# A change to a kernel

A Trainium2 kernel in raw Bass. Each change is traced through the code before it is run; then its result is given, and at the end why.

## The inputs

From the reference program:

~~~python
kernel_name = 'mk_vit_tower_d2_tok_img256_r4_d0c51f'
~~~

The reference program's inputs, by name, type and shape:

~~~text
x: float32 [64, 64, 64, 3]
L0_tok_fc0_w: float32 [3, 64]
L0_tok_fc0_b: float32 [64]
L0_tok_w1r: float32 [4, 64, 64, 16, 16]
L0_tok_w1i: float32 [4, 64, 64, 16, 16]
L0_tok_w2r: float32 [4, 64, 64, 16, 16]
L0_tok_w2i: float32 [4, 64, 64, 16, 16]
L0_tok_pw_w: float32 [4, 64, 64]
L0_tok_pw_b: float32 [4, 64]
L0_tok_gamma: float32 [4, 64]
L0_tok_beta: float32 [4, 64]
L0_tok_fc1_w: float32 [64, 128]
L0_tok_fc1_b: float32 [128]
L0_tok_fc2_w: float32 [128, 1]
L0_tok_fc2_b: float32 [1]
L0_attn_t: float32 [4]
L0_attn_w_qkv: float32 [64, 384]
L0_attn_mem_kv: float32 [2, 4, 32, 4]
L0_attn_w_out: float32 [128, 64]
L0_attn_b_out: float32 [64]
L0_attn_g_out: float32 [64]
L0_attn_g_pre: float32 [64]
L0_ffn_Wg: float32 [8, 64]
L0_ffn_bg: float32 [8]
L0_ffn_W1: float32 [8, 256, 64]
L0_ffn_b1: float32 [8, 256]
L0_ffn_W2: float32 [8, 64, 256]
L0_ffn_b2: float32 [8, 64]
L1_attn_Wq: float32 [64, 64]
L1_attn_bq: float32 [64]
L1_attn_Wk: float32 [64, 64]
L1_attn_bk: float32 [64]
L1_attn_Wv: float32 [64, 64]
L1_attn_bv: float32 [64]
L1_attn_Wo: float32 [64, 64]
L1_attn_bo: float32 [64]
L1_ffn_gate_w: float32 [64, 16]
L1_ffn_gate_b: float32 [16]
L1_ffn_w1: float32 [16, 64, 128]
L1_ffn_b1: float32 [16, 128]
L1_ffn_w2: float32 [16, 128, 64]
L1_ffn_b2: float32 [16, 64]
L1_ffn_gamma: float32 [64]
L1_ffn_beta: float32 [64]
~~~

## The kernel

This version passes the check below. Parts that the changes do not touch are left out, as marked.

~~~python
from contextlib import ExitStack
import numpy as np
import concourse.bass as bass
from concourse import mybir
F32 = mybir.dt.float32
F16 = mybir.dt.float16
ACT = mybir.ActivationFunctionType
ALU = mybir.AluOpType
AX = mybir.AxisListType
P = 128
C = 64
S = 64
PX = S * S
M1, M2 = 16, 16
K1 = 2 * M1
L = 4
CH = 4
NCH = K1 // CH
MC = CH * M2
Q = 4
GI = 2 * Q
BK = 512
EPS = 1e-5
ENGINES = 5
NU = 2 * NCH
ACC = P + 4 * NU + 1
def dft_constants():
# ... lines 28 to 41 left out
    part = np.stack([np.stack([cs, sn], 1), np.stack([sn, -cs], 1)], 0)
# ... lines 43 to 45 left out
    hc, hs = np.cos(h_ang).reshape(2, 32, K1), np.sin(h_ang).reshape(2, 32, K1)
# ... lines 47 to 51 left out
    dc = np.zeros((1, 4 * 2 * K1))
    dc[0, 0] = dc[0, K1] = 1
# ... lines 54 to 65 left out
def tower_layout(x, fc0_w, fc0_b, w1r, w1i, w2r, w2i, pw_w):
    x, fc0_w, fc0_b, pw_w, w1r, w1i, w2r, w2i = (
        np.asarray(t) for t in (x, fc0_w, fc0_b, pw_w, w1r, w1i, w2r, w2i))
    B = x.shape[0]
# ... lines 70 to 89 left out
def build(nc, d, B, out):
    NP, NG = B // 2, B // GI
    MB = 16
    NB = B // MB
    with ExitStack() as ctx:
        def sem(name):
# ... lines 96 to 102 stand in the diff
        ident = sb("ident", [P, P])
        fwq = sb("fwq", [P, 4 * M2])
        ghq = sb("ghq", [P, 8 * K1])
# ... lines 106 to 121 stand in the diff
        bn = sb("bn", [P, 32])
        acc = sb("acc", [P, ACC])
        acc_w = sb("acc_w", [P, ACC])
# ... lines 125 to 132 stand in the diff
        fc1 = sb("fc1", [P, P])
# ... lines 134 to 140 stand in the diff
            assert off + n <= ARENA, (off, shape)
            v = arena[0:parts, off:off + n]
            if len(shape) == 2:
                v = v.rearrange("p (a b) -> p a b", a=shape[0])
            if len(shape) == 3:
                v = v.rearrange("p (a b c) -> p a b c", a=shape[0], b=shape[1])
            if len(shape) == 4:
                v = v.rearrange("p (a b c e) -> p a b c e", a=shape[0], b=shape[1], c=shape[2])
            return v
        banks = ctx.enter_context(nc.psum_tensor("bank", [P, 8, BK], F32))
        bank = [banks[:, i, :] for i in range(8)]
        phase_done = sem("phase_done")
        zeroed = sem("zeroed")
        waited = {e.engine: sem(f"waited_{n}") for n, e in (
            ("sync", nc.sync), ("tensor", nc.tensor), ("scalar", nc.scalar), ("vector", nc.vector), ("gpsimd", nc.gpsimd))}
# ... lines 156 to 168 left out
        fc0_done, fc0_first, fc0_second = sem("fc0_done"), sem("fc0_first"), sem("fc0_second")
        spec0_stored = [sem("spec0_stored_first"), sem("spec0_stored_others")]
        pw0_copied = sem("pw0_copied")
        gram_done, gram_step = sem("gram_done"), sem("gram_step")
        even_loaded, even_step, even_stored = sem("even_loaded"), sem("even_step"), sem("even_stored")
        S0 = 2 * MC * C
# ... lines 175 to 177 left out
        S0 += 768 * NQ + 2048
        v0 = at(S0, B, K1)
        S0 += B * K1
        f0m = at(S0, 4, P)
# ... lines 182 to 189 stand in the diff
        def sync_spectrum0(sp):
            sp.dma_start(g0, d["c_g0"]).then_inc(x0_loaded[0], 16)
            for j, (a, b) in enumerate(X0_LOADS):
# ... lines 193 to 205 stand in the diff
                pe.wait_ge(x0_loaded[x0_load_of[i]], X0_COUNT[x0_load_of[i]])
                if i > 0:
# ... lines 208 to 214 left out
            def cols0(i):
# ... lines 216 to 218 left out
                for k in range(4):
                    part, wh = k // 2, k % 2
# ... lines 221 to 248 left out
                if (i, 1) in ROUND_AT:
                    channels0(ROUND_AT[i, 1])
            for r in range(LAST, 4 * NB):
                channels0(r)
# ... lines 253 to 272 stand in the diff
            def cols_out(i):
                dve.wait_ge(cols0_done, i + 1)
                dve.tensor_copy(v0[:, 8 * i:8 * i + 8, :].rearrange("p b k -> p (b k)"), bank[2 + i % 2][:, 0:256]).then_inc(cols0_copied, 1)
            def rows_out(i):
# ... lines 277 to 279 left out
                dve.tensor_copy(z0[i % 2][0:96], banks[0:96, 0:2, :].rearrange("p a (b x) -> p (a b) x", b=2)
                                ).then_inc(rows0_copied, 1)
            def channels_out(r):
                dve.wait_ge(fc0_done, 2 * r + 1)
# ... lines 284 to 291 stand in the diff
                if (i, 0) in ROUND_AT:
                    channels_out(ROUND_AT[i, 0])
# ... lines 294 to 299 left out
            dve.wait_ge(gram_done, 1)
            for u in range(2):
                half_p = slice(u * C, (u + 1) * C)
                dve.tensor_copy(wx[half_p, :], bank[0][half_p, u * C:(u + 1) * C]).then_inc(pw0_copied, 1)
                dve.tensor_copy(wxd[:, u * C:(u + 1) * C], bank[0][0:3, 0:C]).then_inc(pw0_copied, 1)
# ... lines 305 to 318 stand in the diff
        N_CONST = 16 * (5 + 2 + 12 + 3 + 3)
        def scalar_spectrum0(act):
            act.dma_start(f0c, d["c_f0"]).then_inc(cols_loaded, 16)
            for u in range(2):
                act.dma_start(z0[u][96:97], d["c_dc"].rearrange("a (q x) -> a q x", q=1).to_broadcast([1, 4, 256])
# ... lines 324 to 330 stand in the diff
            for u in range(2):
                act.dma_start(fb2[u * C:(u + 1) * C, :], d["c_fb2"]).then_inc(const_loaded, 16)
            act.wait_ge(zeroed, 2)
            for u in range(2):
                half_p = slice(u * C, (u + 1) * C)
                act.dma_start(fc0b[half_p, :], d["fc0_b"].rearrange("(c a) -> c a", a=1)).then_inc(const_loaded, 16)
                act.dma_start(fc0t[half_p, C * u:C * u + 3], d["fc0_t"]).then_inc(const_loaded, 16)
                act.dma_start(pw[half_p, u * C:(u + 1) * C], d["pw_t"][0]).then_inc(const_loaded, 16)
                act.dma_start(wst[half_p, :], d["pw_t"][0]).then_inc(const_loaded, 16)
# ... lines 340 to 344 left out
            for r in range(4 * NB):
                act.wait_ge(fc0_done, 2 * r + 2)
# ... lines 347 to 357 stand in the diff
                cols = slice(k * EV * C, (k + 1) * EV * C)
                if n > 0:
                    pool.wait_ge(even_stored, 16 * n)
                pool.dma_start(ev_w, d["w_modes"][l, 0, :, k * EV:(k + 1) * EV].rearrange("p m o -> p (m o)")).then_inc(even_loaded, 16)
                pool.dma_start(ev_t, d["w_turned"][l, :, k * EV:(k + 1) * EV].rearrange("p m o -> p (m o)")).then_inc(even_loaded, 16)
                a = C if k * EV == M1 else 0
                pool.wait_ge(even_loaded, 32 * n + 32)
                pool.tensor_scalar(ev_w[:, a:], ev_w[:, a:], 0.5, None, ALU.mult).then_inc(even_step, 1)
                pool.tensor_scalar(ev_t, ev_t, sign[:], None, ALU.mult).then_inc(even_step, 1)
                pool.wait_ge(even_step, 3 * n + 2)
                pool.tensor_tensor(ev_w[:, a:], ev_w[:, a:], ev_t[:, a:], ALU.add).then_inc(even_step, 1)
                pool.wait_ge(even_step, 3 * n + 3)
                pool.dma_start(w_even[l, :, cols], ev_w).then_inc(even_stored, 16)
# ... lines 371 to 378 stand in the diff
            pool.memset(ones[:], 1.0).then_inc(zeroed, 1)
            pool.wait_ge(zeroed, 6)
            pool.memset(sign[0:C, :], 0.5).then_inc(zeroed, 1)
            pool.wait_ge(zeroed, 7)
            pool.memset(sign[C:P, :], -0.5).then_inc(zeroed, 1)
            pool.wait_ge(zeroed, 8)
# ... lines 385 to 394 left out
        prod_done, prod_copied, crossed, s_squared = sem("prod_done"), sem("prod_copied"), sem("crossed"), sem("s_squared")
        mix_open, mix_done, mixed_turned = sem("mix_open"), sem("mix_done"), sem("mixed_turned")
        mixed_stored = [sem("mixed_stored_even"), sem("mixed_stored_odd")]
        bn_step, bn_sum, bn_root = sem("bn_step"), sem("bn_sum"), sem("bn_root")
        HB = C // 2
        W_AT = 0
        S_AT = W_AT + 3 * MC * C
        R_AT = S_AT + 3 * B * MC
# ... lines 403 to 420 stand in the diff
            return l * (S_USES[c % 3] * 16) + (c // 3 * 16 + 16)
        def load_weights(sp, l, c):
            sp.dma_start(w_sb[c % 3], d["w_modes"][l, c]).then_inc(w_loaded[c % 3], 16)
        def load_modes(sp, l, c):
            sp.dma_start(w_sb[0][:, K1:], d["w_modes"][l, c, :, K1:]).then_inc(w_loaded[0], 16)
        def load_even(sp, l):
            sp.dma_start(w_sb[0][:, 0:K1].rearrange("p m o -> p (m o)"), w_even[l]).then_inc(w_loaded[0], 16)
        def sync_mix(sp, l, first, final=False):
# ... lines 429 to 436 left out
            def store(c):
                sp.wait_ge(mixed_turned, (l * NCH + c) * 4 + 4)
                sp.sem_inc(waited[sp.engine], 1)
                for t in range(4):
                    row = t % 2 * C + t // 2 * HB
# ... lines 442 to 471 left out
        def tensor_mix(pe, l):
            def product(n):
                c, v = n // 2, n % 2
                if v == 0:
                    pe.wait_ge(real_down, l * NCH + c + 1)
                    pe.wait_ge(imag_up, l * NCH + c + 1)
# ... lines 478 to 481 left out
                if n > 1:
                    pe.wait_ge(mixed_turned, (l * NU + n - 1) * 2)
                    pe.sem_inc(waited[pe.engine], 1)
                z = both(c)
# ... lines 486 to 521 stand in the diff
                                    mm.then_inc(mix_open, 1)
                mm.then_inc(mix_done, 1)
            product(0)
            for n in range(NU):
# ... lines 526 to 528 left out
            pe.wait_ge(bn_step, l * BN_STEPS + 4)
            pe.sem_inc(waited[pe.engine], 1)
            pe.matmul(bank[0][:, 0:2], half[:], bn[:, 8:10], start=True, stop=True).then_inc(bn_sum, 1)
        def scalar_mix(act, l, first):
            def rotate(c):
                act.wait_ge(s_loaded[c % 3], s_count(l, c))
                act.sem_inc(waited[act.engine], 1)
# ... lines 536 to 562 stand in the diff
            act.sem_inc(waited[act.engine], 1)
            act.activation(bn[:, 14:15], bn[:, 13:14], ACT.Sqrt).then_inc(bn_root, 1)
        BN_STEPS = 12
        def vector_mix(dve, l, first):
            def rotate(c):
                dve.wait_ge(s_loaded[c % 3], s_count(l, c))
                dve.sem_inc(waited[dve.engine], 1)
# ... lines 570 to 605 stand in the diff
            base = l * BN_STEPS
            dve.wait_ge(layer_loaded, l * 96 + 96)
            dve.wait_ge(crossed, (l * NU + NU) * 2)
            dve.sem_inc(waited[dve.engine], 1)
            dve.tensor_tensor(acc_p[:], acc[:], acc_w[:], ALU.mult).then_inc(bn_step, 1)
            dve.scalar_tensor_tensor(out=bn[:, 9:10], in0=dc[:, 1:2], scalar=0.5, in1=dc[:, 0:1], op0=ALU.mult, op1=ALU.add).then_inc(bn_step, 1)
            dve.wait_ge(bn_step, base + 2)
            dve.tensor_reduce(bn[:, 8:9], acc_p[:], AX.X, ALU.add).then_inc(bn_step, 1)
# ... lines 614 to 630 left out
        NS = 4
# ... lines 632 to 636 left out
        next_done, evicted, squared = sem("next_done"), sem("evicted"), sem("squared")
        px_turned = sem("px_turned")
        wdft_done, wdft_turned, hdft_done, hdft_turned = (
            sem("wdft_done"), sem("wdft_turned"), sem("hdft_done"), sem("hdft_turned"))
        spec_stored = sem("spec_stored")
        grp = [at(u * PX, M2, GI, HB) for u in range(2)]
        a2 = [at(2 * PX + u * PX // 2, C, 2, M1) for u in range(2)]
        F_AT = 3 * PX
        pb = [at(F_AT + k * PX, 2, PX // 2) for k in (2, 0, 3, 1)]
        F_AT += NS * PX
        hT = [at(F_AT + u * PX, 2, HB, 2, 32) for u in range(2)]
        F_AT += 2 * PX
# ... lines 649 to 657 stand in the diff
        QUAD = [slice(32 * i, 32 * i + 32) for i in range(4)]
        chunk = lambda p, T: pb[p % NS][:, :, T * BK:(T + 1) * BK]
        slot = lambda s: banks[:, 2 * s:2 * s + 2, :]
        def load_group(sp, l, g, cs):
            if g > 1:
                sp.wait_ge(rows_done, (l * NP + (g - 1) * Q) * 2)
# ... lines 664 to 699 left out
        def turn_rows(dve, l, p, hc, s):
# ... lines 701 to 703 left out
            dve.transpose(a2[p % 2].rearrange("p (v c) a m -> p v (c a m)", v=2)[:, :, hc * 512:(hc + 1) * 512],
                          slot(s)).then_inc(rows_turned, 1)
        def add_p(dve, l, p, T, s):
            if T == 0:
                dve.wait_ge(p_loaded[p % NS], l * (USES * 16) + (USES * 16 + p // NS * 16 + 16))
                dve.sem_inc(waited[dve.engine], 1)
# ... lines 710 to 716 stand in the diff
                sp.sem_inc(spec_stored, 16)
            def store(p):
                sp.wait_ge(evicted, (l * NP + p) * 4 + 4)
                sp.sem_inc(waited[sp.engine], 1)
                for i in range(2):
                    sp.dma_start(y_dram[p].rearrange("(v c) (i x) -> i c v x", v=2, i=2)[i], pb[p % NS][CHAN[i]]).then_inc(p_stored[p % NS], 16)
# ... lines 723 to 728 stand in the diff
                else:
                    load_pair(sp, l, p)
# ... lines 731 to 738 stand in the diff
                    load_piece(sp, l, n)
                if n > 1 and (n - 2) % Q == Q - 1:
                    store_spectra((n - 2) // Q)
                if n == NP - 2:
                    load_modes(sp, l + 1, 0)
                    if first:
                        sp.wait_ge(even_stored, 16 * N_EVEN * L)
# ... lines 746 to 760 left out
            sp.wait_ge(spec_stored, l * (NG * 16) + (NG * 16 + 16))
            sp.sem_inc(waited[sp.engine], 1)
        def tensor_fuse(pe, l, first):
# ... lines 764 to 770 stand in the diff
                n = l * NP + p
                if T == 0:
                    pe.wait_ge(rows_turned, n * 2 + 2)
                    if p > 0:
# ... lines 775 to 786 stand in the diff
                    for i in range(2):
                        for v in range(2):
                            mm = pe.matmul(bank[2 * Y_SLOT[T] + i][CHAN[v], :], wx[CHAN[i], :], pb[p % NS][CHAN[i], v, T * BK:(T + 1) * BK],
                                           start=False, stop=True, tile_position=(i * C, v * C))
                mm.then_inc(y_done, 1)
            def next_of(p, T):
                n = l * NP + p
                if p == 0 and T == 0:
                    pe.wait_ge(pw_loaded, l * 32 + 32)
                    pe.sem_inc(waited[pe.engine], 1)
                pe.wait_ge(h_made, n * 4 + T + 1)
# ... lines 798 to 807 stand in the diff
                        mm = pe.matmul(bank[2 * NEXT_SLOT[T] + v][CHAN[i], :], wst[CHAN[v], :], pb[p % NS][CHAN[v], i, T * BK:(T + 1) * BK],
                                       start=True, stop=True, tile_position=(v * C, i * C))
                mm.then_inc(next_done, 1)
            def w_dft(p, i):
# ... lines 812 to 819 stand in the diff
                        for c in range(4):
                            mm = pe.matmul(bank[4 + g][QUAD[c], 0:256], fwq[QUAD[g], s * 32:(s + 1) * 32],
                                           hT[p % 2][QUAD[g], i, :, s, c * CQ:(c + 1) * CQ],
                                           start=(s == 0), stop=(s == 1), tile_position=(32 * g, 32 * c))
                mm.then_inc(wdft_done, 1)
# ... lines 825 to 832 stand in the diff
                    for j in range(4):
                        ro, v = j // 2, j % 2
                        col = (k * 2 + ro) * K1
                        for c in range(4):
                            mm = pe.matmul(bank[4 + c][QUAD[j], 256:512], ghq[QUAD[c], col:col + K1],
                                           t1[p % 2][QUAD[c], hh * 2 + v, :, :, ri * M2:(ri + 1) * M2],
                                           start=(k == 0), stop=(k == 3), tile_position=(32 * c, 32 * j))
# ... lines 840 to 871 stand in the diff
                if first:
                    act.wait_ge(y_done, n * 4 + T + 1)
                    act.activation(chunk(p, T), slot(Y_SLOT[T]), ACT.Gelu, bias=shift[:], scale=scale[:]).then_inc(h_made, 1)
                else:
                    act.wait_ge(y_added, n * 4 + T + 1)
                    act.activation(chunk(p, T), chunk(p, T), ACT.Gelu, bias=shift[:], scale=scale[:]).then_inc(h_made, 1)
            def evict(p, T):
                n = l * NP + p
                act.wait_ge(px_turned, n * 4 + T + 1)
# ... lines 881 to 903 stand in the diff
            def add(p, T):
                if not first:
                    add_p(dve, l, p, T, Y_SLOT[T])
            def px_turn(p, T):
                n = l * NP + p
                dve.wait_ge(h_made, n * 4 + T + 1)
                if T == 0 and p > 1:
                    dve.wait_ge(wdft_done, n * 2 - 2)
                dve.transpose(hT[p % 2].rearrange("p i h s c -> p i (h s c)")[:, :, T * BK:(T + 1) * BK], chunk(p, T)).then_inc(px_turned, 1)
            def w_turn(p, i):
# ... lines 914 to 917 left out
                dve.transpose(t1[p % 2][:, :, i].rearrange("p g c k -> p g (c k)"),
                              banks[:, 4:8, 0:256].rearrange("p g (h c) -> p g c h", c=CQ)).then_inc(wdft_turned, 1)
            def h_turn(p):
                g, q = p // Q, p % Q
                dve.wait_ge(hdft_done, l * NP + p + 1)
# ... lines 923 to 929 stand in the diff
            for n in range(NP + 2):
                now, before, after = n < NP, 0 < n <= NP, n + 1 < NP
# ... lines 932 to 960 stand in the diff
            gpsimd_negate(pool, l + 1)
            if first:
# ... lines 963 to 965 left out
                pool.wait_ge(even_stored, 16 * N_EVEN * L)
# ... lines 967 to 992 left out
        def tensor_last(pe):
# ... lines 994 to 1002 left out
            def y_of(p, T):
                if T == 0:
                    pe.wait_ge(rows_turned, R + p * 2 + 2)
                    if p > 0:
                        pe.wait_ge(y_added, A + p * 4)
                if T == 1:
                    pe.wait_ge(y_added, A + p * 4 + 1)
                if T > 1:
                    if p < NP - 1:
                        pe.wait_ge(rows_turned, R + p * 2 + 1 + T)
                    else:
                        pe.wait_ge(y_added, A + p * 4 + T)
                spectral(pe, p, T, 0, True).then_inc(y_done, 1)
            def first(k, i):
# ... lines 1017 to 1026 left out
            def second(k):
# ... lines 1028 to 1032 left out
                for j in range(4):
                    i, v = j // 2, j % 2
                    mm = pe.matmul(bank[6 + g % 2][32 * j:32 * j + 32, :], win[:, 31 - w:63 - w],
                                   gb[(2 * k + i) % NB_G][:, v * BK:(v + 1) * BK], start=(w == 0), stop=(w == 15),
                                   tile_position=(0, 32 * j))
# ... lines 1038 to 1041 left out
            for n in range(NP + 1):
                now, before, after = n < NP, n > 0, n + 1 < NP
# ... lines 1044 to 1071 left out
        def scalar_last(act):
            A = (L - 1) * NP * 4
            def gelu(p, T):
                act.wait_ge(y_added, A + p * 4 + T + 1)
                act.activation(chunk(p, T), chunk(p, T), ACT.Gelu, bias=shift[:], scale=scale[:]).then_inc(h_made, 1)
# ... lines 1077 to 1175 left out
        def sync_load_weights(sp):
            load = lambda dst, src: sp.dma_start(dst, src).then_inc(tail_loaded, 16)
            row = lambda name: d[name].rearrange("(a c) -> a c", a=1)
# ... lines 1179 to 1211 left out
        def vector_norm(dve, k, src, dst, after=None):
# ... lines 1213 to 1228 left out
            def scale(h):
# ... lines 1230 to 1247 left out
        RMS, NRMS = steps("square", "sumsq", "root", "floor", "inverse", "scale")
# ... lines 1249 to 1511 left out
        comb_dram = [nc.dram_tensor(f"comb{m}", [(E0, E1)[m], TG * BK], F32, kind="Internal").ap() for m in range(2)]
# ... lines 1513 to 1539 left out
        def sync_comb(sp, m):
# ... lines 1541 to 1545 left out
            def load(g):
# ... lines 1547 to 1549 left out
                for h in range(2):
                    part = slice(h * pairs // 2, (h + 1) * pairs // 2)
# ... lines 1552 to 1563 left out
        def vector_ones(dve, keep):
            def after(h):
# ... lines 1566 to 1636 left out
        def tensor_experts(pe, m):
# ... lines 1638 to 1649 left out
            def second(i):
# ... lines 1651 to 1654 left out
                for a in range(2):
                    mm = pe.matmul(bank[6 + G % 2][a * C:(a + 1) * C, :], w2[m][:, (i % ST // H * 2 + a) * H + i % H, :],
                                   hid[n % 4][:, a * BK:(a + 1) * BK], start=(i % ST == 0), stop=(a == 1 and i % ST == ST - 1),
                                   tile_position=(0, a * C))
                mm.then_inc(ex_used, 1)
            def bias(G):
                pe.matmul(bank[6 + G % 2][0:C, :], b2[m], combT[0:E, G, :], start=False, stop=True,
                          tile_position=(0, 0)).then_inc(y_sum, 1)
# ... lines 1663 to 1747 left out
        def tensor_self(pe):
            def project(g):
                u = g % 2
                for j in range(2):
                    pe.matmul(lane_bank[u][1][PAR[j], :], selfw[C:P, j * C:(j + 1) * C], xT2[C:P, g, :], start=True, stop=True,
                              tile_position=(C, j * C))
# ... lines 1754 to 2085 left out
    B = x.shape[0]
# ... lines 2087 to 2090 left out
~~~

## The check

Each version is built for the chip and then run in the instruction-level simulator with its race detector on. The run must end, and the outputs must be finite and agree with the reference within bounds. A version can fail by a data race, a semaphore race, a deadlock, NaN or inf, wrong values, a read of memory that it has not written, or a refusal by the build. The simulator fills memory that was never written with NaN and refuses most reads of bytes that still belong to an earlier tile.

## Change 1, to the kernel above

~~~diff
--- before.py
+++ after.py
@@ -96,7 +96,7 @@
             return ctx.enter_context(nc.semaphore(name))
         def sb(name, shape):
             return ctx.enter_context(nc.sbuf_tensor(name, shape, F32))
-        spec_in = nc.dram_tensor("spec_in", [NCH, P, B, MC], F32, kind="Internal").ap()
+        spec_in = nc.dram_tensor("spec_in", [NCH, P, NG, MC * GI], F32, kind="Internal").ap()
         spec_out = nc.dram_tensor("spec_out", [NCH, P, NG, 2, GI * C // 2], F32, kind="Internal").ap()
         y_dram = nc.dram_tensor("y_dram", [NP, P, PX], F32, kind="Internal").ap()
         w_even = nc.dram_tensor("w_even", [L, P, K1 * C], F32, kind="Internal").ap()
@@ -106,16 +106,13 @@
         ga = sb("ga", [P, 2 * S])
         fb2 = sb("fb2", [P, 2 * S])
         half = sb("half", [P, P])
-        pw = sb("pw", [P, P])
         wx = sb("wx", [P, C])
-        wxd = sb("wxd", [3, P])
         wst = sb("wst", [P, C])
         wneg = sb("wneg", [P, C])
         pwb = sb("pwb", [P, 1])
         pwx = sb("pwx", [P, 1])
         gamma = sb("gamma", [P, 1])
         beta = sb("beta", [P, 1])
-        fc0t = sb("fc0t", [P, P])
         fc0b = sb("fc0b", [P, 1])
         scale = sb("scale", [P, 1])
         shift = sb("shift", [P, 1])
@@ -125,8 +122,6 @@
         acc_p = sb("acc_p", [P, ACC])
         dc = sb("dc", [P, 2])
         sel = sb("sel", [96, 3])
-        same = sb("same", [96, 96])
-        gram = sb("gram", [96, 96])
         gram_x = sb("gram_x", [96, 3])
         ones = sb("ones", [P, 1])
         sign = sb("sign", [P, 1])
@@ -134,7 +129,7 @@
         fc1b = sb("fc1b", [P, 1])
         fc2 = sb("fc2", [P, 1])
         fc2b = sb("fc2b", [P, 1])
-        ARENA = 46208
+        ARENA = 47232
         arena = sb("arena", [P, ARENA])
         def at(off, *shape, parts=P):
             n = int(np.prod(shape))
@@ -182,8 +177,13 @@
         f0c = at(S0 + 512, 4, P, parts=97)
         g0 = at(S0 + 1024, P)
         S0 += 1024 + P
-        spec0 = [at(S0 + t * NCH * MB * MC, NCH, MB, 2, K1) for t in range(3)]
-        assert S0 + 3 * NCH * MB * MC <= ARENA - 1152
+        spec0 = [at(S0 + t * NCH * MB * MC, NCH, MB * MC) for t in range(3)]
+        by_image = lambda t, k: spec0[t % 3][:, k].rearrange("p (g r k b) -> p r g b k", g=MB // GI, r=2, k=K1)
+        S0 += 3 * NCH * MB * MC
+        fc0t, pw, wxd = at(S0, P), at(S0 + P, P), at(S0 + 2 * P, P, parts=3)
+        same, gram = at(S0 + 3 * P, 96, parts=96), at(S0 + 3 * P + 96, 96, parts=96)
+        EV_AT = ARENA - 2176
+        assert S0 + 3 * P + 192 <= EV_AT
         ROUND_AT = {(i, h): (i - 3) * 2 + h for i in range(3, NQ + 1) for h in range(2)}
         LAST = len(ROUND_AT)
         fc0_set = lambda r: 4 if r <= LAST or r % 2 == 0 else 0
@@ -193,13 +193,13 @@
                 sp.dma_start(x0_all[:, 4 * a:4 * b], d["x_rows"][4 * a:4 * b].rearrange("q p x -> p q x")).then_inc(x0_loaded[j], 16)
             load_modes(sp, 0, 0)
             load_weights(sp, 0, 1)
-            sp.wait_ge(even_stored, 64)
-            load_even(sp, 0)
             for t in range(NB):
                 sp.wait_ge(fc0_first, 4 * t + 4)
                 sp.wait_ge(fc0_second, 4 * t + 4)
-                sp.dma_start(spec_in[:, :, t * MB:(t + 1) * MB, :].rearrange("h p b m -> p h (b m)"),
-                             spec0[t % 3].rearrange("p h b m k -> p h (b m k)")).then_inc(spec0_stored[min(t, 1)], 16)
+                gs = slice(t * MB // GI, (t + 1) * MB // GI)
+                sp.dma_start(spec_in[:, :, gs].rearrange("h p g x -> p h (g x)"), spec0[t % 3]).then_inc(spec0_stored[min(t, 1)], 16)
+            sp.wait_ge(even_stored, 64)
+            load_even(sp, 0)
             sp.wait_ge(spec0_stored[1], 16 * (NB - 1))
         def tensor_spectrum0(pe):
             def rows0(i):
@@ -253,20 +253,20 @@
             pe.wait_ge(const_loaded, N_CONST)
             pe.wait_ge(fc0_first, 4 * NB)
             pe.wait_ge(fc0_second, 4 * NB)
-            pe.matmul(bank[0][:, 0:P], fc0t[:], pw[:], start=True, stop=True)
-            pe.matmul(bank[1][:, 0:1], pw[:], fc0b[:], start=True, stop=True).then_inc(gram_done, 1)
+            pe.matmul(bank[0][:, 0:P], fc0t, pw, start=True, stop=True)
+            pe.matmul(bank[1][:, 0:1], pw, fc0b[:], start=True, stop=True).then_inc(gram_done, 1)
             for i in range(4 * NQ):
                 for wh in range(2):
                     x = x0_all[:, i, wh * 96:(wh + 1) * 96]
                     mm = pe.matmul(bank[2][0:96, 0:96], x, x, start=(i == 0 and wh == 0), stop=(i == 4 * NQ - 1 and wh == 1))
             mm.then_inc(gram_done, 1)
             pe.wait_ge(gram_step, 1)
-            pe.matmul(bank[4][0:96, 0:3], gram[:], sel[:], start=True, stop=True).then_inc(gram_done, 1)
+            pe.matmul(bank[4][0:96, 0:3], gram, sel[:], start=True, stop=True).then_inc(gram_done, 1)
             pe.wait_ge(gram_step, 2)
             pe.matmul(bank[5][0:3, 0:3], gram_x[:], sel[:], start=True, stop=True).then_inc(gram_done, 1)
             pe.wait_ge(gram_step, 3)
             pe.wait_ge(pw0_copied, 5)
-            pe.matmul(bank[6][0:3, 0:P], gram_x[0:3], wxd[:], start=True, stop=True).then_inc(gram_done, 1)
+            pe.matmul(bank[6][0:3, 0:P], gram_x[0:3], wxd, start=True, stop=True).then_inc(gram_done, 1)
             pe.wait_ge(gram_step, 4)
             pe.matmul(bank[7][:, 0:1], acc_p[0:3, 0:P], ones[0:3], start=True, stop=True).then_inc(gram_done, 1)
         def vector_spectrum0(dve):
@@ -284,8 +284,9 @@
                 if r == 12:
                     dve.wait_ge(spec0_stored[0], 16)
                 k, b = r % 4 * 2, fc0_set(r)
-                dve.tensor_copy(spec0[r // 4 % 3][:, k].rearrange("p b r k -> p r b k"),
-                                banks[:, b:b + 2, :].rearrange("p r (b k) -> p r b k", b=MB)).then_inc(fc0_first, 1)
+                for h in range(2):
+                    i = dve.tensor_copy(by_image(r // 4, k)[:, h], banks[:, b + h, :].rearrange("p (g b k) -> p g b k", g=MB // GI, b=GI))
+                i.then_inc(fc0_first, 1)
             for i in range(NQ + 1):
                 if i < NQ:
                     rows_out(i)
@@ -305,14 +306,14 @@
             dve.tensor_copy(pwx[:], bank[1][:, 0:1]).then_inc(pw0_copied, 1)
             dve.wait_ge(const_loaded, N_CONST)
             dve.wait_ge(gram_done, 2)
-            dve.tensor_tensor(gram[:], bank[2][0:96, 0:96], same[:], ALU.mult).then_inc(gram_step, 1)
+            dve.tensor_tensor(gram, bank[2][0:96, 0:96], same, ALU.mult).then_inc(gram_step, 1)
             dve.wait_ge(gram_done, 3)
             dve.tensor_copy(gram_x[:], bank[4][0:96, 0:3]).then_inc(gram_step, 1)
             dve.wait_ge(gram_done, 4)
             dve.tensor_copy(gram_x[0:3], bank[5][0:3, 0:3]).then_inc(gram_step, 1)
             dve.wait_ge(gram_done, 5)
             dve.wait_ge(pw0_copied, 5)
-            dve.tensor_tensor(acc_p[0:3, 0:P], bank[6][0:3, 0:P], wxd[:], ALU.mult).then_inc(gram_step, 1)
+            dve.tensor_tensor(acc_p[0:3, 0:P], bank[6][0:3, 0:P], wxd, ALU.mult).then_inc(gram_step, 1)
             dve.wait_ge(gram_done, 6)
             dve.tensor_scalar(acc[:, 0:1], bank[7][:, 0:1], 0.5, None, ALU.mult).then_inc(gram_step, 1)
             dve.wait_ge(gram_step, 5)
@@ -324,7 +325,7 @@
                               ).then_inc(cols_loaded, 16)
             act.dma_start(f0m, d["fc0_modes"]).then_inc(cols_loaded, 16)
             loads = [(ident[:], "c_ident"), (fwq[:], "c_fw_q"), (ghq[:], "c_gh_q"), (ga[:], "c_ga"), (half[:], "c_half"),
-                     (sel[:], "c_sel"), (same[:], "c_same")]
+                     (sel[:], "c_sel"), (same, "c_same")]
             for dst, name in loads:
                 act.dma_start(dst, d[name]).then_inc(const_loaded, 16)
             act.dma_start(acc_w[:], d["c_acc"].to_broadcast([P, ACC])).then_inc(const_loaded, 16)
@@ -347,11 +348,12 @@
                 if r == 12:
                     act.wait_ge(spec0_stored[0], 16)
                 k, b = r % 4 * 2 + 1, fc0_set(r) + 2
-                act.activation(spec0[r // 4 % 3][:, k].rearrange("p b r k -> p r b k"),
-                               banks[:, b:b + 2, :].rearrange("p r (b k) -> p r b k", b=MB), ACT.Copy).then_inc(fc0_second, 1)
+                for h in range(2):
+                    i = act.activation(by_image(r // 4, k)[:, h], banks[:, b + h, :].rearrange("p (g b k) -> p g b k", g=MB // GI, b=GI), ACT.Copy)
+                i.then_inc(fc0_second, 1)
         EV = 8
         N_EVEN = K1 // EV
-        ev_w, ev_t = at(ARENA - 1152, EV * C), at(ARENA - 1152 + EV * C, EV * C)
+        ev_w, ev_t = at(EV_AT, EV * C), at(EV_AT + EV * C, EV * C)
         def gpsimd_even(pool, l):
             for k in range(N_EVEN):
                 n = l * N_EVEN + k
@@ -371,8 +373,8 @@
         def gpsimd_negate(pool, n):
             pool.tensor_scalar(wneg[C:P, :], wst[C:P, :], -1.0, None, ALU.mult).then_inc(negated, 1)
         def gpsimd_spectrum0(pool):
-            pool.memset(fc0t[:], 0.0).then_inc(zeroed, 1)
-            pool.memset(pw[:], 0.0).then_inc(zeroed, 1)
+            pool.memset(fc0t, 0.0).then_inc(zeroed, 1)
+            pool.memset(pw, 0.0).then_inc(zeroed, 1)
             pool.memset(bn[:], 0.0).then_inc(zeroed, 1)
             pool.memset(acc[:], 0.0).then_inc(zeroed, 1)
             pool.memset(dc[:], 0.0).then_inc(zeroed, 1)
@@ -403,18 +405,19 @@
         M_AT = R_AT + 2 * B * MC
         X_AT = M_AT + 4 * B * HB
         w_sb = [at(W_AT + u * MC * C, MC, C) for u in range(3)]
-        s_sb = [at(S_AT + u * B * MC, B, MC) for u in range(3)]
-        r_sb = [at(R_AT + u * B * MC, B, MC) for u in range(2)]
+        s_sb = [at(S_AT + u * B * MC, NG, MC * GI) for u in range(3)]
+        r_sb = [at(R_AT + u * B * MC, NG, MC * GI) for u in range(2)]
         m_sb = [at(M_AT + 2 * u * B * HB, NG, 2, GI * HB) for u in range(2)]
         x2 = [at(X_AT + 4 * BK * v, 4 * BK) for v in range(2)]
         junk = at(X_AT + 8 * BK, 2 * BK)
         junk_dc = at(X_AT + 10 * BK, 2 * B)
         ROW = (slice(0, C), slice(C, P))
+        quarter = lambda v, h: banks[:, 4 * v + 2 * h:4 * v + 2 * h + 2, :].rearrange("p q x -> p (q x)")
         W_USES = [len(range(u, NCH, 3)) + (u == 0) for u in range(3)]
         S_USES = [len(range(u, NCH, 3)) for u in range(3)]
         def both(c):
             s_at, r_at = S_AT + c % 3 * B * MC, R_AT + c % 2 * B * MC
-            return at(s_at, 2, r_at - s_at)[:, :, 0:B * MC].rearrange("p r (b m) -> p r b m", b=B)
+            return at(s_at, 2, r_at - s_at)[:, :, 0:B * MC].rearrange("p r (g m b) -> p r g m b", g=NG, m=MC)
         def w_count(l, c):
             return l * (W_USES[c % 3] * 16) + (c // 3 * 16 + 16 + (16 if c % 3 == 0 else 0))
         def s_count(l, c):
@@ -486,36 +489,33 @@
                 for q in range(4):
                     for h in range(2):
                         m0 = v * K1 + h * M1 + 4 * q
-                        if q % 2 == 0:
-                            mm = pe.matmul(bank[4 * v + q][ROW[h], :], wst[ROW[0], :],
-                                           z[ROW[0], :, :, m0:m0 + 4].rearrange("p r b m -> p m r b"),
-                                           start=True, stop=True, tile_position=(0, h * C))
-                        else:
-                            o = bank[4 * v + q][ROW[h], :].rearrange("p (k r b) -> p k r b", k=4, r=2)
-                            for r in range(2):
-                                mm = pe.matmul(o[:, :, r, :], (wst, wneg)[r][ROW[1], :],
-                                               z[ROW[1], 1 - r, :, m0:m0 + 4].rearrange("p b m -> p m b"),
-                                               start=True, stop=True, tile_position=(C, h * C))
-                mm.then_inc(prod_done, 1)
+                        o = bank[4 * v + q][ROW[h], :].rearrange("p (k r g b) -> p r g k b", k=4, r=2, g=NG)
+                        for r in range(2):
+                            part = z[ROW[0], r] if q % 2 == 0 else z[ROW[1], 1 - r]
+                            w = wst[ROW[0], :] if q % 2 == 0 else (wst, wneg)[r][ROW[1], :]
+                            mm = pe.matmul(o[:, r], w, part[:, :, m0:m0 + 4, :].rearrange("p g m b -> p g (m b)"),
+                                           start=True, stop=True, tile_position=(q % 2 * C, h * C))
+                    if q % 2 == 1:
+                        mm.then_inc(prod_done, 1)
             def spectra(n):
                 c, v = n // 2, n % 2
                 z = both(c)
                 if v == 0:
                     pe.wait_ge(w_loaded[c % 3], w_count(l, c))
-                pe.wait_ge(prod_copied, l * NU + n + 1)
-                pe.sem_inc(waited[pe.engine], 1)
                 for turn in range(4):
                     pair, swap = turn % 2, turn // 2
-                    if swap == 1:
+                    if swap == 0:
+                        pe.wait_ge(prod_copied, (l * NU + n) * 2 + pair + 1)
+                    else:
                         pe.wait_ge(mix_open, (l * NU + n) * 4 + 2 * pair + 2)
-                        pe.sem_inc(waited[pe.engine], 1)
+                    pe.sem_inc(waited[pe.engine], 1)
                     for k in range(4):
                         for h in range(2):
                             for row in range(2):
                                 q = 2 * pair + (row + swap) % 2
                                 mode = v * K1 + h * M1 + 4 * q + k
                                 mm = pe.matmul(bank[4 * v + q][ROW[h], k * 2 * B:(k + 1) * 2 * B],
-                                               w_sb[c % 3][ROW[row], mode, :], z[ROW[row], :, :, mode],
+                                               w_sb[c % 3][ROW[row], mode, :], z[ROW[row], :, :, mode, :],
                                                start=(swap == 0 and k == 0), stop=(swap == 1 and k == 3),
                                                tile_position=(row * C, h * C))
                                 if swap == 0 and k == 3 and h == 1:
@@ -536,27 +536,31 @@
                 if c > 1:
                     act.wait_ge(mix_done, (l * NCH + c) * 2 - 2)
                 act.activation(r_sb[c % 2][0:C], s_sb[c % 3][C:P], ACT.Copy, scale=-1.0).then_inc(imag_up, 1)
-            def copy_product(n):
+            def copy_product(n, h):
                 v = n % 2
-                act.wait_ge(prod_done, l * NU + n + 1)
-                act.activation(x2[v], banks[:, 4 * v:4 * v + 4, :].rearrange("p q x -> p (q x)"), ACT.Copy, scale=2.0).then_inc(prod_copied, 1)
-            def square(n):
-                v = n % 2
-                act.wait_ge(mix_done, l * NU + n + 1)
+                act.wait_ge(prod_done, (l * NU + n) * 2 + h + 1)
                 act.sem_inc(waited[act.engine], 1)
-                if n == 0:
+                act.activation(x2[v][:, 2 * BK * h:2 * BK * (h + 1)], quarter(v, h), ACT.Copy, scale=2.0).then_inc(prod_copied, 1)
+            def square(n, h):
+                if h == 0:
+                    act.wait_ge(mix_done, l * NU + n + 1)
+                else:
+                    act.wait_ge(crossed, (l * NU + n) * 2 + 1)
+                act.sem_inc(waited[act.engine], 1)
+                if n == 0 and h == 0:
                     act.activation(junk_dc[C:P], bank[0][C:P, 0:2 * B], ACT.Square, accum_out=acc[C:P, ACC - 1:ACC])
-                for h in range(2):
-                    act.wait_ge(s_squared, (l * NU + n) * 2 + h)
-                    act.sem_inc(waited[act.engine], 1)
-                    act.activation(junk, banks[:, 4 * v + 2 * h:4 * v + 2 * h + 2, :].rearrange("p q x -> p (q x)"), ACT.Square,
-                                   accum_out=acc[:, P + 2 * n + h:P + 2 * n + h + 1]).then_inc(s_squared, 1)
+                act.wait_ge(s_squared, (l * NU + n) * 2 + h)
+                act.sem_inc(waited[act.engine], 1)
+                act.activation(junk, quarter(n % 2, h), ACT.Square, accum_out=acc[:, P + 2 * n + h:P + 2 * n + h + 1]).then_inc(s_squared, 1)
             rotate(0)
-            copy_product(0)
+            for h in range(2):
+                copy_product(0, h)
             for n in range(NU):
-                square(n)
+                square(n, 0)
                 if n + 1 < NU:
-                    copy_product(n + 1)
+                    for h in range(2):
+                        copy_product(n + 1, h)
+                square(n, 1)
                 if n % 2 == 0 and n // 2 + 1 < NCH:
                     rotate(n // 2 + 1)
             act.wait_ge(bn_step, l * BN_STEPS + 7)
@@ -570,36 +574,42 @@
                 if c > 1:
                     dve.wait_ge(mix_done, (l * NCH + c) * 2 - 2)
                 dve.tensor_copy(r_sb[c % 2][C:P], s_sb[c % 3][0:C]).then_inc(real_down, 1)
-            def cross(n):
+            def cross(n, h):
                 v = n % 2
-                for h in range(2):
-                    dve.wait_ge(s_squared, (l * NU + n) * 2 + h + 1)
+                if h == 1:
+                    dve.wait_ge(mix_done, l * NU + n + 1)
+                    dve.wait_ge(prod_copied, (l * NU + n) * 2 + 2)
+                else:
+                    dve.wait_ge(s_squared, (l * NU + n) * 2 + 1)
+                dve.sem_inc(waited[dve.engine], 1)
+                if n == 0 and h == 0:
+                    dve.tensor_reduce(dc[0:C, 0:1], bank[0][0:C, 0:B], AX.X, ALU.add)
+                    dve.tensor_reduce(dc[0:C, 1:2], x2[0][0:C, 0:B], AX.X, ALU.add).then_inc(bn_step, 1)
+                    dve.wait_ge(bn_step, l * BN_STEPS + 1)
                     dve.sem_inc(waited[dve.engine], 1)
-                    if n == 0 and h == 0:
-                        dve.tensor_reduce(dc[0:C, 0:1], bank[0][0:C, 0:B], AX.X, ALU.add)
-                        dve.tensor_reduce(dc[0:C, 1:2], x2[0][0:C, 0:B], AX.X, ALU.add).then_inc(bn_step, 1)
-                        dve.wait_ge(bn_step, l * BN_STEPS + 1)
-                        dve.sem_inc(waited[dve.engine], 1)
-                        if first:
-                            dve.scalar_tensor_tensor(out=dc[0:C, 1:2], in0=pwx[0:C], scalar=-2.0 * B * PX, in1=dc[0:C, 1:2],
-                                                     op0=ALU.mult, op1=ALU.add)
-                            dve.scalar_tensor_tensor(out=acc[0:C, 1:2], in0=pwx[0:C], scalar=-2.0, in1=dc[0:C, 0:1],
-                                                     op0=ALU.mult, op1=ALU.mult)
-                    p2 = x2[v][:, 2 * BK * h:2 * BK * (h + 1)]
-                    i = P + 2 * NU + 2 * n + h
-                    dve.scalar_tensor_tensor(out=p2, in0=banks[:, 4 * v + 2 * h:4 * v + 2 * h + 2, :].rearrange("p q x -> p (q x)"), scalar=1.0, in1=p2,
-                                             op0=ALU.mult, op1=ALU.mult, accum_out=acc[:, i:i + 1]).then_inc(crossed, 1)
+                    if first:
+                        dve.scalar_tensor_tensor(out=dc[0:C, 1:2], in0=pwx[0:C], scalar=-2.0 * B * PX, in1=dc[0:C, 1:2],
+                                                 op0=ALU.mult, op1=ALU.add)
+                        dve.scalar_tensor_tensor(out=acc[0:C, 1:2], in0=pwx[0:C], scalar=-2.0, in1=dc[0:C, 0:1],
+                                                 op0=ALU.mult, op1=ALU.mult)
+                p2 = x2[v][:, 2 * BK * h:2 * BK * (h + 1)]
+                i = P + 2 * NU + 2 * n + h
+                dve.scalar_tensor_tensor(out=p2, in0=quarter(v, h), scalar=1.0, in1=p2, op0=ALU.mult, op1=ALU.mult,
+                                         accum_out=acc[:, i:i + 1]).then_inc(crossed, 1)
             def turn(n):
                 c, v = n // 2, n % 2
                 if v == 0 and c > 1:
                     dve.wait_ge(mixed_stored[c % 2], l * (NCH * 32) + (c // 2 * 64))
                     dve.sem_inc(waited[dve.engine], 1)
+                dve.wait_ge(s_squared, (l * NU + n) * 2 + 2)
+                dve.sem_inc(waited[dve.engine], 1)
                 modes = banks[:, 4 * v:4 * v + 4, :].rearrange("p q (k r b) -> p b r (q k)", k=4, r=2)
                 for j in range(2):
                     dve.transpose(m_sb[c % 2][:, 4 * j:4 * j + 4, v, :], modes[:, 32 * j:32 * j + 32]).then_inc(mixed_turned, 1)
             rotate(0)
             for n in range(NU):
-                cross(n)
+                cross(n, 1)
+                cross(n, 0)
                 turn(n)
                 if n % 2 == 0 and n // 2 + 1 < NCH:
                     rotate(n // 2 + 1)
@@ -649,9 +659,10 @@
         CQ = 8
         t1 = [at(F_AT + u * 2048, 4, 2, CQ, 32) for u in range(2)]
         F_AT += 4096
-        xs = at(F_AT, NCH, GI, 2, K1)
+        xs = at(F_AT, NCH, 2, K1, GI)
         F_AT += NCH * GI * 2 * K1
-        assert F_AT <= ARENA - 1152
+        assert F_AT <= EV_AT
+        junk_p = at(ARENA - 2 * BK, 2 * BK)
         hpx = lambda v: v.rearrange("p (h x) -> p h x", h=2)
         HPX = PX // 2
         CHAN = (slice(0, C), slice(C, P))
@@ -710,7 +721,7 @@
             dve.wait_ge(y_done, (l * NP + p) * 4 + T + 1)
             dve.tensor_tensor(chunk(p, T), slot(s), chunk(p, T), ALU.add).then_inc(y_added, 1)
         ROWS_SLOT = (0, 1)
-        Y_SLOT = (0, 0, 1, 0)
+        Y_SLOT = (0, 1, 1, 0)
         NEXT_SLOT = (0, 1, 1, 1)
         def sync_fuse(sp, l, first):
             if first:
@@ -723,6 +734,7 @@
             def load(p):
                 if p >= NS:
                     sp.wait_ge(p_stored[p % NS], l * (USES * 32) + p // NS * 32)
+                    sp.wait_ge(squared, (l * NP + p - NS) * 4 + 4)
                     sp.sem_inc(waited[sp.engine], 1)
                 if first:
                     load_x(sp, p)
@@ -731,8 +743,7 @@
             def store_spectra(g):
                 sp.wait_ge(hdft_turned, (l * NP + g * Q + Q) * 2)
                 sp.sem_inc(waited[sp.engine], 1)
-                sp.dma_start(spec_in[:, :, g * GI:(g + 1) * GI, :].rearrange("h p b m -> p h (b m)"),
-                             xs.rearrange("p h b m k -> p h (b m k)")).then_inc(spec_stored, 16)
+                sp.dma_start(spec_in[:, :, g].rearrange("h p x -> p h x"), xs.rearrange("p h m k b -> p h (m k b)")).then_inc(spec_stored, 16)
             load_group(sp, l, 0, slice(NCH - 1, NCH))
             for n in range(NP + 2):
                 if n < NP:
@@ -764,7 +775,7 @@
             drained = h_made if first else y_added
             def rows_of(p, hc):
                 if p > 0:
-                    pe.wait_ge(drained, (l * NP + p) * 4 - 2 + hc)
+                    pe.wait_ge(drained, (l * NP + p) * 4 - 3 + 2 * hc)
                     pe.sem_inc(waited[pe.engine], 1)
                 rows(pe, l, p, hc, ROWS_SLOT[hc])
             def y_of(p, T):
@@ -775,12 +786,15 @@
                         pe.wait_ge(drained, n * 4)
                     if first:
                         pe.wait_ge(p_loaded[p % NS], p // NS * 32 + 32)
-                if T == 1:
-                    pe.wait_ge(drained, n * 4 + 1)
-                if T == 2 and p > 0:
-                    pe.wait_ge(squared, n * 4)
+                if T == 1 and p > 0:
+                    pe.wait_ge(evicted, n * 4 - 1)
+                if T == 2:
+                    if p > 0:
+                        pe.wait_ge(evicted, n * 4)
+                    else:
+                        pe.wait_ge(drained, n * 4 + 2)
                 if T == 3:
-                    pe.wait_ge(squared, n * 4 + 1)
+                    pe.wait_ge(evicted, n * 4 + 1)
                 pe.sem_inc(waited[pe.engine], 1)
                 mm = spectral(pe, p, T, Y_SLOT[T], not first)
                 if first:
@@ -798,10 +812,15 @@
                 if T < 2:
                     if p < NP - 1:
                         pe.wait_ge(rows_turned, n * 2 + 3 + T)
+                    elif T == 1:
+                        pe.wait_ge(drained, n * 4 + 3)
+                if T == 2:
+                    pe.wait_ge(evicted, n * 4 + 2)
+                if T == 3:
+                    if p < NP - 1:
+                        pe.wait_ge(drained, n * 4 + 6)
                     else:
-                        pe.wait_ge(drained, n * 4 + 2 + T)
-                else:
-                    pe.wait_ge(squared, n * 4 + T)
+                        pe.wait_ge(evicted, n * 4 + 3)
                 pe.sem_inc(waited[pe.engine], 1)
                 for i in range(2):
                     for v in range(2):
@@ -812,8 +831,10 @@
                 n = l * NP + p
                 if i == 0:
                     pe.wait_ge(px_turned, n * 4 + 4)
-                if p > 0 or i > 0:
-                    pe.wait_ge(wdft_turned, n * 2 + i)
+                    if p > 0:
+                        pe.wait_ge(hdft_turned, n * 2)
+                else:
+                    pe.wait_ge(wdft_turned, n * 2 + 1)
                 pe.sem_inc(waited[pe.engine], 1)
                 for s in range(2):
                     for g in range(4):
@@ -825,8 +846,6 @@
             def h_dft(p):
                 n = l * NP + p
                 pe.wait_ge(wdft_turned, n * 2 + 2)
-                if p > 0:
-                    pe.wait_ge(hdft_turned, n * 2)
                 pe.sem_inc(waited[pe.engine], 1)
                 for k in range(4):
                     hh, ri = k // 2, k % 2
@@ -840,32 +859,32 @@
                 mm.then_inc(hdft_done, 1)
             rows_of(0, 0)
             rows_of(0, 1)
-            for n in range(NP + 1):
-                now, before, after = n < NP, n > 0, n + 1 < NP
+            for n in range(NP + 2):
+                now, before, after = n < NP, 0 < n <= NP, n + 1 < NP
                 if now:
                     y_of(n, 0)
-                if before:
-                    next_of(n - 1, 2)
-                if now:
                     y_of(n, 1)
+                if n > 1:
+                    h_dft(n - 2)
                 if before:
                     next_of(n - 1, 3)
                 if after:
                     rows_of(n + 1, 0)
+                if now:
+                    y_of(n, 2)
                 if before:
                     w_dft(n - 1, 0)
                 if now:
-                    y_of(n, 2)
                     next_of(n, 0)
                 if after:
                     rows_of(n + 1, 1)
-                if before:
-                    w_dft(n - 1, 1)
                 if now:
                     y_of(n, 3)
                     next_of(n, 1)
                 if before:
-                    h_dft(n - 1)
+                    w_dft(n - 1, 1)
+                if now:
+                    next_of(n, 2)
         def scalar_fuse(act, l, first):
             def gelu(p, T):
                 n = l * NP + p
@@ -881,23 +900,34 @@
                 act.wait_ge(next_done, n * 4 + T + 1)
                 act.sem_inc(waited[act.engine], 1)
                 act.activation(chunk(p, T), slot(NEXT_SLOT[T]), ACT.Copy).then_inc(evicted, 1)
-                act.activation(slot(NEXT_SLOT[T]), slot(NEXT_SLOT[T]), ACT.Square, accum_out=acc[:, p * 4 + T:p * 4 + T + 1]).then_inc(squared, 1)
+            def square(p, T):
+                n = l * NP + p
+                act.wait_ge(evicted, n * 4 + T + 1)
+                act.wait_ge(squared, n * 4 + T)
+                act.sem_inc(waited[act.engine], 1)
+                act.activation(junk_p.rearrange("p (i x) -> p i x", i=2), chunk(p, T), ACT.Square,
+                               accum_out=acc[:, p * 4 + T:p * 4 + T + 1]).then_inc(squared, 1)
             for n in range(NP + 1):
                 now, before = n < NP, n > 0
                 if before:
                     evict(n - 1, 1)
+                    evict(n - 1, 2)
+                    gelu(n - 1, 3)
+                    square(n - 1, 0)
                 if now:
                     gelu(n, 0)
                 if before:
-                    evict(n - 1, 2)
+                    square(n - 1, 1)
+                    evict(n - 1, 3)
                 if now:
                     gelu(n, 1)
                 if before:
-                    evict(n - 1, 3)
+                    square(n - 1, 2)
                 if now:
                     gelu(n, 2)
                     evict(n, 0)
-                    gelu(n, 3)
+                if before:
+                    square(n - 1, 3)
         def vector_fuse(dve, l, first):
             if first:
                 dve.sem_inc(y_added, 4 * NP)
@@ -923,7 +953,7 @@
                 if q == 0:
                     dve.wait_ge(spec_stored, l * (NG * 16) + (g * 16 + 16))
                 for b in range(2):
-                    dve.transpose(xs[:, :, b * Q + q, :, :],
+                    dve.transpose(xs[:, :, :, :, b * Q + q],
                                   banks[:, 4:8, 256 + b * 128:256 + (b + 1) * 128].rearrange("p q (c k) -> p k q c", c=CQ)).then_inc(hdft_turned, 1)
             turn_rows(dve, l, 0, 0, ROWS_SLOT[0])
             turn_rows(dve, l, 0, 1, ROWS_SLOT[1])
@@ -932,29 +962,26 @@
                 if now:
                     add(n, 0)
                 if before:
-                    px_turn(n - 1, 2)
+                    px_turn(n - 1, 3)
+                if now:
+                    add(n, 1)
+                    px_turn(n, 0)
                 if n > 1:
                     h_turn(n - 2)
-                if now:
-                    add(n, 1)
-                if before:
-                    px_turn(n - 1, 3)
                 if after:
                     turn_rows(dve, l, n + 1, 0, ROWS_SLOT[0])
                 if now:
                     add(n, 2)
+                    px_turn(n, 1)
                 if before:
                     w_turn(n - 1, 0)
-                if now:
-                    px_turn(n, 0)
                 if after:
                     turn_rows(dve, l, n + 1, 1, ROWS_SLOT[1])
                 if now:
+                    px_turn(n, 2)
                     add(n, 3)
                 if before:
                     w_turn(n - 1, 1)
-                if now:
-                    px_turn(n, 1)
         def gpsimd_fuse(pool, l, first):
             pool.wait_ge(pw_loaded, l * 32 + 32)
             pool.sem_inc(waited[pool.engine], 1)
~~~

### Trace

1. Hunks in order.
- spec_in changes to [NCH, P, NG, MC*GI].
- pw, wxd, fc0t, same and gram move from own tensors into the arena. ARENA grows to 47232.
- spec0 is laid out flat with the view `by_image`. EV_AT replaces ARENA - 1152.
- sync_spectrum0 stores per group range, and `load_even` moves behind the stores.
- spectrum0 matmuls and copies use the new views. Each evacuation into `spec0` becomes two instructions, one per bank.
- Mix: s_sb, r_sb and `both` get the (g m b) layout. prod_done and prod_copied now count two per n. square and cross are split by half, and turn gains an s_squared wait.
- Fuse: xs is relaid, junk_p added, Y_SLOT becomes (0,1,1,0), and load gains a squared wait.
- Fuse PE: changed waits in rows_of, y_of, next_of, w_dft and h_dft, and a new loop order.
- Fuse ACT: evict and square are separated in a new order. Fuse DVE: new order and new xs target.

2. Space. The arena adds 1024 words and five tensors leave (128+128+128+96+96 = 576), a net 448 words or 1792 bytes per partition. The arena is 188928 bytes and the other printed tensors come to roughly 7 KB, so the sum is near 196 KB against about 208 KB. It fits.

3. Does by_image match its storage? MB*MC = 16*64 = 1024, and g*r*k*b = 2*2*32*8 = 1024. `by_image(..)[:, h]` gives p g b k, and the bank view gives p, 2, 8, 32 over 512 columns. Shapes agree. The increment sits on the second copy, and that engine's queue is strict FIFO. For r = 12 the wait on spec0_stored[0] remains.

4. Mix, n = 0. product(0) increments prod_done after q = 1 and q = 3, reaching 2. copy_product(0,0) waits 1 and copy_product(0,1) waits 2, and prod_copied reaches 2. spectra(0) turn 0 waits 1 and turn 1 waits 2. cross(0,1) on banks 2,3 waits mix_done 1, while square(0,0) takes banks 0,1 and raises s_squared to 1. cross(0,0) then waits s_squared 1, and square(0,1) waits crossed 1. No bank is touched by both at once. turn(0) waits s_squared 2.
Could this cycle? ACT places copy_product(1,*) between square(0,0) and square(0,1). product(1) has n = 1, so the `n > 1` wait is absent. For n = 5, product(5) needs mixed_turned 8, which is turn(3), which needs s_squared 8, given by square(3,1), already issued before square(4,0). No cycle.

5. Fuse, slot reuse on PE. Slot 0 runs y0(n), rows(n+1,0), next0(n), y3(n), y0(n+1). rows(n+1,0) waits drained 4n+1; next0 waits rows_turned 2n+3; y3 waits evicted 4n+1; y0(n+1) waits drained 4n+4. Each covers its predecessor.
Slot 1 runs y1(n), next3(n-1), y2(n), rows(n+1,1), next1(n), next2(n). y1 waits evicted 4n-1 (next2 of n-1), next3(n-1) waits drained 4(n-1)+6 = 4n+2 (y1 of n), y2 waits evicted 4n, rows waits drained 4n+3, next1 waits rows_turned 2n+4, and next2 waits evicted 4n+2. The reuse is guarded against races. Whether these waits can all be met depends on ACT's order.

6. Take a layer with first false: `drained = h_made if first else y_added`. next3(0) waits y_added 6, which is DVE's add(1,1). DVE runs add(1,0), px_turn(0,3), add(1,1). px_turn(0,3) needs h_made 4, ACT's gelu(0,3), which precedes everything that needs next3. This case closes.

7. Now first true, l = 0. drained is h_made, and the only relevant increments come from gelu in scalar_fuse. ACT at n = 0: gelu(0,0), gelu(0,1), gelu(0,2), evict(0,0). h_made is 3.
ACT at n = 1: evict(0,1), evict(0,2), gelu(0,3) gives h_made 4, square(0,0), gelu(1,0) gives h_made 5, square(0,1), then evict(0,3), and only after it gelu(1,1).
evict(0,3) executes `act.wait_ge(next_done, n * 4 + T + 1)`, which is next_done >= 4.

8. Who gives next_done 4? PE at n = 1 runs y_of(1,0), y_of(1,1), then next_of(0,3). For T == 3 and p = 0 < NP - 1 it waits `pe.wait_ge(drained, n * 4 + 6)`, so h_made >= 6. The sixth increment is gelu(1,1), behind evict(0,3) on ACT's in-order queue. Thus PE waits for gelu(1,1), ACT waits for next_of(0,3), and neither moves.
Could h_made reach 6 some other way? The DVE's `dve.sem_inc(y_added, 4 * NP)` raises y_added, not h_made. h_made is otherwise incremented in scalar_last, later in ACT's program. NP = B/2 with B a multiple of MB = 16, so NP >= 8 and the branch is taken.

9. Is first really true for some layer? The call sites are left out. Yet scalar_fuse, sync_fuse (`load_x`) and vector_fuse all carry the first branch, spectrum0 exists for layer 0 and load_even is called for layer 0, so layer 0 with first true is what the printed code supports. The old order had evict(n-1,3) behind gelu(n,1), old Y_SLOT[1] was 0 and next3 waited on squared; that cycle is new with this change.

10. Remaining places. square(p,T) reads the chunk after evicted and load(p) waits `squared` before reuse, so the fourth square is covered. The junk_p writes are chained by squared. h_dft(n-2) now precedes w_dft(n-1,0), which waits hdft_turned 2(n-1); DVE's h_turn(n-2) comes before w_turn(n-1,0). No second cycle appears there.

11. Weighing: spectrum0 and mix show no earlier fault in the printed lines. The layer 0 fuse stands still at pair 1 on every schedule: ACT in evict(0,3), PE in next_of(0,3). The forecast is a deadlock; the residual doubt is the unseen call sites.

Verdict before the run: it deadlocks (chance of passing: 5 in 100).

### Result

The version failed with a data race.

~~~text
RaceCondition: Single-core race (core 0)
READ(ones) without proper synchronization with prior op WRITE(ones) which is Pool instruction #10, but this READ is only synchronized with Pool instructions through #6.
Prior Instruction I-42432 :  PL Memset out=[dt.float32@ones_set:[[1, 128], [1, 1]]] mode=Const constant=1065353216  update:S[zeroed]++1
Current Instruction I-2110 :  PE Matmult wait:S[gram_step]>=4 out=[dt.float32@bank_set+3584:[[4096, 128], [1, 1]]] in=[dt.float32@ones_set:[[1, 3], [1, 1]], dt.float32@acc_p_set:[[193, 3], [1, 128]]] start_tensor_calc=True stop_tensor_calc=True tile_size=(32, 128) tile_position=(0, 0)  update:S[gram_done]++1
~~~

## Trying a fix

The last gram matmul reads `ones`, Pool #10, while PE is ordered only through #6. The six memsets from `fc0t` to `ones` make #6 the one of `pw`: `act.wait_ge(zeroed, 2)` reaches PE through `const_loaded`. Before the change, Sync waited `even_stored` 64 ahead of every spec0 store, and the r = 12 wait on `spec0_stored[0]` handed Pool's whole history to DVE and ACT. Moving `load_even` behind the stores cut that path. PE needs `zeroed` 6; through `gram_done` 6 this also orders DVE's write of `acc` after its memset. A wait there keeps the stores early. Steps 7 and 8 also hold: `next_of(0, 3)` needs `h_made` 6 while `evict(0, 3)` precedes `gelu(1, 1)`. ACT must issue that gelu first.

~~~diff
--- before.py
+++ after.py
@@ -268,4 +268,5 @@
             pe.wait_ge(pw0_copied, 5)
             pe.matmul(bank[6][0:3, 0:P], gram_x[0:3], wxd, start=True, stop=True).then_inc(gram_done, 1)
+            pe.wait_ge(zeroed, 6)
             pe.wait_ge(gram_step, 4)
             pe.matmul(bank[7][:, 0:1], acc_p[0:3, 0:P], ones[0:3], start=True, stop=True).then_inc(gram_done, 1)
@@ -919,8 +920,8 @@
                 if before:
                     square(n - 1, 1)
-                    evict(n - 1, 3)
                 if now:
                     gelu(n, 1)
                 if before:
+                    evict(n - 1, 3)
                     square(n - 1, 2)
                 if now:
~~~

`ones` gives the sixth increment of `zeroed`, and Pool's seventh follows a wait for six, so the new count is neither unreachable nor racy. With the swap, `gelu(n, 1)` needs only `y_of(n, 1)`, which needs `evict(n - 1, 2)`, already issued; `next_of(n - 1, 3)` then runs and `evict(n - 1, 3)` follows. The counts of `evicted` and `squared` keep their order. Left-out waits, and another order that the moved `load_even` supplied, remain the risk. Chance of passing: 77 in 100.

The patched version passed the check.

The run confirms the two hunks together, in the simulator; the patched version was not run on a chip. Neither hunk was tested alone, so the deadlock and its swap stay a reading of the code. The wait supplies the lost order and `load_even` stays behind the stores. The forecast's "needs only" is false where `first` is false: that gelu waits `y_added`. The call that puts Pool's stores after its memsets is left out, but `ev_t`, which is added into the stored data, is first multiplied by `sign`, which Pool sets only after its wait for `zeroed` 6.

## Why change 1 failed

The rule is in the Trainium skill's "Trainium Architecture — The Big Picture": engines run in parallel and are ordered only by semaphores. Before the change, Sync's wait for Pool's stores covered the memsets, and that order reached DVE and ACT, and from them PE, through a wait meant for `spec0` reuse.

On a chip the missing order is real too. Yet the printed Pool memsets come early and PE's read late, so actual harm is unclear and not run.

The trace in hindsight. Step 1 noted that "`load_even` moves behind the stores", but no later step followed that wait. Step 3 closed with "For r = 12 the wait on spec0_stored[0] remains". The wait stands, but it no longer implies that Pool has finished its memsets. Step 11's "spectrum0 and mix show no earlier fault" was therefore false. Listing who writes `ones`, and by which semaphore PE learns of it, would have shown the race.

Steps 7 and 8 hold on recount. Their deadlock comes later than the spectrum0 race, so the first run did not reach it. The patched version lacks it, since `evict(n - 1, 3)` now follows `gelu(n, 1)`. A build with only the wait added was not run.

To carry over. When a semaphore wait is moved later on one engine, list what that engine releases in between, and check whether other engines relied on the chain for ordering against unrelated writes such as early memsets.
